# A change to a kernel

A Trainium2 kernel in raw Bass. Each change is traced through the code before it is run; then its result is given, and at the end why.

## The inputs

From the reference program:

~~~python
kernel_name = 'mk_perceiver_d1_seqx_r4_5b818a'
~~~

The reference program's inputs, by name, type and shape:

~~~text
x: float32 [2, 256, 256]
ctx_1024: float32 [2, 4096, 256]
L0_xattn_w_q: float32 [256, 1024]
L0_xattn_w_k: float32 [256, 1024]
L0_xattn_w_v: float32 [256, 1024]
L0_xattn_w_o: float32 [1024, 256]
L0_attn_wq: float32 [256, 256]
L0_attn_wk: float32 [256, 256]
L0_attn_wv: float32 [256, 256]
L0_attn_wo: float32 [256, 256]
L0_ffn_Wg: float32 [256, 8]
L0_ffn_bg: float32 [8]
L0_ffn_W1: float32 [8, 256, 256]
L0_ffn_b1: float32 [8, 256]
L0_ffn_W2: float32 [8, 256, 256]
L0_ffn_b2: float32 [8, 256]
~~~

## The kernel

This version passes the check below. Parts that the changes do not touch are left out, as marked.

~~~python
from contextlib import ExitStack
import concourse.bass as bass
from concourse import mybir
FP32 = mybir.dt.float32
FP16 = mybir.dt.float16
BF16 = mybir.dt.bfloat16
ALU = mybir.AluOpType
ACT = mybir.ActivationFunctionType
AX = mybir.AxisListType
P = 128
B, TQ, TK, D = 2, 256, 4096, 256
T = B * TQ
NT = T // P
NC = D // P
XH, XD = 16, 64
HP = XH // 2
STEPS = HP * B
SLOTS = TK // P
KCH = TK // 512
CS = 512 // P
WS = 16.0
XSCALE = XD ** -0.5 / WS
MS = 256.0
# ... lines 24 to 29 stand in the diff
MX = 3
PK = 5
PV = 6
PM = 7
K_AT = {1: 0, 4: 1, 8: 2, 11: 3, 14: 4, 17: 5, 20: 6, 23: 7}
V_AT = {2: 1, 6: 2, 10: 3, 14: 4, 18: 5, 22: 6, 26: 7, 30: 0}
# ... lines 36 to 41 stand in the diff
NV = 4
def perceiver(nc, x, ctx, wq, wk, wv, wo, aq, ak, av, ao, gw, gb, w1, b1, w2, b2, out):
    stack = ExitStack()
    def sb(name, shape, dt=FP32):
        return stack.enter_context(nc.sbuf_tensor(name, shape, dt))
    def sem(name):
        return stack.enter_context(nc.semaphore(name))
    with stack:
        ps = stack.enter_context(nc.psum_tensor("ps", [P, 8, 512], FP32))
# ... lines 51 to 56 left out
        v_sb = sb("v_sb", [P, NV, CS, P])
# ... lines 58 to 74 left out
        ident = sb("ident", [P, P])
# ... lines 76 to 84 left out
        lo32 = ctx_lo[:, :, :, :].rearrange("p b c k -> p (b c k)").bitcast(FP32)
        w1_sb = hi32[:, 0:4096].rearrange("p (e c n) -> p e c n", e=E, c=NC)
        w2_sb = hi32[:, 4096:8192].rearrange("p (e c n) -> p e c n", e=E, c=NC)
        a_raw = lo32[:, 0:2048].rearrange("p (w t n) -> p w t n", w=4, t=NC)
        aqk_T = lo32[:, 2048:4096].rearrange("p (w c h d) -> p w c h d", w=2, c=NC, h=SH)
        avo_T = lo32[:, 4096:5120].rearrange("p (w c n) -> p w c n", w=2, c=NC)
        k1_32 = k1[:, :, :, :].rearrange("p b h k -> p (b h k)").bitcast(FP32)
# ... lines 92 to 125 stand in the diff
        s_wqk = [sem("s_wqk0"), sem("s_wqk1")]
        s_wv = [sem("s_wv0"), sem("s_wv1")]
        s_wo = [sem("s_wo0"), sem("s_wo1")]
        s_k2 = [sem("s_k2a"), sem("s_k2b")]
        s_ln = sem("s_ln")
# ... lines 131 to 142 left out
        s_v = sem("s_v")
# ... lines 144 to 147 left out
        s_sum = sem("s_sum")
# ... lines 149 to 155 left out
        s_red = sem("s_red")
# ... lines 157 to 162 left out
        s_ya = sem("s_ya")
        s_ps = sem("s_ps")
        s_aw = sem("s_aw")
        s_ew = sem("s_ew")
        s_small = sem("s_small")
        s_out = sem("s_out")
        s_tc = sem("s_tc")
        s_vec = sem("s_vec")
        s_vone = sem("s_vone")
        s_at = sem("s_at")
        s_ac = sem("s_ac")
        s_y = sem("s_y")
        s_x1 = sem("s_x1")
        s_qk = sem("s_qk")
# ... lines 177 to 192 stand in the diff
        s_ge = sem("s_ge")
        s_bt = sem("s_bt")
        s_bc = sem("s_bc")
# ... lines 196 to 198 left out
        s_dv = sem("s_dv")
# ... lines 200 to 212 left out
        def first_step(hp, b):
            return isinstance(hp, int) and hp == 0 and b == 0
# ... lines 215 to 227 stand in the diff
            sp.dma_start(w1_sb.rearrange("p e c n -> p (e c) n"),
                         w1.rearrange("e (c p) n -> p (e c) n", p=P)).then_inc(s_ew, 16)
# ... lines 230 to 273 stand in the diff
                    for t in range(NT):
# ... lines 275 to 300 stand in the diff
                if i >= 2:
                    pe.wait_ge(s_qx, i - 1)
                for c in range(NC):
                    mm = pe.matmul(ps[:, bank, :],
                                   aqk_T[:, w, c, 4 * g:4 * g + 4, :].rearrange("p h d -> p (h d)"),
                                   xnT[:, c, :], start=(c == 0), stop=(c == NC - 1))
                mm.then_inc(s_qk, 1)
            def lengths(i):
# ... lines 309 to 356 stand in the diff
            for t in range(NT):
                for c in range(NC):
                    mm = pe.matmul(ps[:, t, 0:D], xnT[:, c, t * P:(t + 1) * P], avo_T[:, 1, c, :],
                                   start=(c == 0), stop=(c == NC - 1))
                mm.then_inc(s_y, 1)
            pe.wait_ge(s_small, 64)
            pe.transpose(ps[:, 7, 0:E * NC], b1_raw[:, :], ident[0:E * NC, 0:E * NC]).then_inc(s_bt, 1)
            pe.wait_ge(s_ln, 3 * LN)
# ... lines 365 to 374 left out
            pe.wait_ge(s_x1, NT)
            pe.wait_ge(s_bc, 1)
            def hidden(i):
# ... lines 378 to 382 left out
                                   xnT[:, c, :], start=(c == 0), stop=(c == NC - 1))
                mm.then_inc(s_h, 1)
# ... lines 385 to 391 stand in the diff
                pe.wait_ge(s_hm, i + 1)
                for t in range(NT):
                    mm = pe.matmul(ps[:, t, 0:D], hid_m[:, i % 2, t * P:(t + 1) * P],
                                   w2_sb[:, e, it, :], start=False, stop=(i == E * NC - 1))
                mm.then_inc(s_y, 1)
            pe.wait_ge(s_g, 10)
# ... lines 398 to 404 stand in the diff
            for i in range(E * NC + 1):
                if i < E * NC:
                    hidden(i)
                if i >= 1:
                    outer(i - 1)
        def root_of_variance(act, part):
# ... lines 411 to 426 stand in the diff
                    nc.scalar.activation(xnT[:, c, :], ps[:, bank + c, :], ACT.Copy).then_inc(s_xc, 1)
            root_of_variance(act, 1)
            take_xnT(NC, 4)
            act.wait_ge(s_vp, NT)
            act.wait_ge(s_vone, 2)
            for t in range(NT):
# ... lines 433 to 439 stand in the diff
                    act.wait_ge(s_nm, i - 1)
                nc.scalar.activation(square[:, i % 2, :], ps[:, 4 + i % 2, :], ACT.Square) \
                    .then_inc(s_sq, 1)
            def rows(i):
                w, g = divmod(i, 4)
                act.wait_ge(s_nm, i + 1)
                if w == 0:
                    nc.scalar.activation(qx[:, g, :], ps[:, 4 + i % 2, :], ACT.Identity,
                                         bias=vecs[:, 1:2]).then_inc(s_qx, 1)
                else:
                    nc.scalar.activation(kx[:, g, :], ps[:, 4 + i % 2, :], ACT.Identity,
                                         bias=vecs[:, 0:1], scale=vecs[:, 4:5]).then_inc(s_qx, 1)
            for i in range(9):
                if i < 8:
# ... lines 454 to 476 stand in the diff
            nc.scalar.activation(b1_T[:, :], ps[:, 7, 0:E * NC], ACT.Copy).then_inc(s_bc, 1)
            take_xnT(3 * NC, 4)
            act.wait_ge(s_g, 2)
# ... lines 480 to 485 stand in the diff
                if i >= 2:
# ... lines 487 to 492 stand in the diff
                    dve.wait_ge(s_y, count(t))
# ... lines 494 to 551 stand in the diff
                return v.unsqueeze(2).to_broadcast([P, NT, E])
            dve.wait_ge(s_gl, 1)
            logits = ps[:, 6, 0:NT * E].rearrange("p (t e) -> p t e", e=E)
            nc.vector.tensor_reduce(gs[:, 0, :], logits, AX.X, ALU.max).then_inc(s_g, 1)
            dve.wait_ge(s_g, 1)
            nc.vector.tensor_tensor(lg[:, :, :], logits, per_token(gs[:, 0, :]), ALU.subtract) \
                .then_inc(s_g, 1)
            dve.wait_ge(s_ge, 1)
            nc.vector.tensor_reduce(gs[:, 1, :], ge[:, :, :], AX.X, ALU.add).then_inc(s_g, 1)
            dve.wait_ge(s_g, 3)
            nc.vector.reciprocal(gs[:, 1, :], gs[:, 1, :]).then_inc(s_g, 1)
            dve.wait_ge(s_g, 4)
            nc.vector.tensor_tensor(lg[:, :, :], ge[:, :, :], per_token(gs[:, 1, :]), ALU.mult) \
                .then_inc(s_g, 1)
            dve.wait_ge(s_g, 5)
            nc.vector.tensor_reduce(gs[:, 2, :], lg[:, :, :], AX.X, ALU.max).then_inc(s_g, 1)
            dve.wait_ge(s_g, 6)
# ... lines 569 to 575 stand in the diff
            nc.vector.tensor_reduce(gs[:, 3, :], best[:, :, :], AX.X, ALU.max).then_inc(s_g, 1)
            dve.wait_ge(s_g, 9)
            nc.vector.tensor_tensor(best[:, :, :], best[:, :, :], per_token(gs[:, 3, :]),
                                    ALU.is_equal).then_inc(s_g, 1)
            for i in range(E * NC):
# ... lines 581 to 583 left out
                if i >= 2:
                    dve.wait_ge(s_y, NT + i - 1)
                nc.vector.tensor_tensor(hid_m[:, i % 2, :], hid[:, i % 2, :], ps[:, 6 + e % 2, :],
                                        ALU.mult).then_inc(s_hm, 1)
# ... lines 588 to 590 left out
        def _(sp):
# ... lines 592 to 600 left out
            def load_wo(par, hp):
                sp.dma_start(wo_raw[:, par, :], wo[bass.ds(hp * P, P), :]).then_inc(s_wo[par], 16)
            def copy_k2(n, par):
                for half in range(2):
                    sp.wait_ge(s_kh, n * (2 * KCH) + KCH * (half + 1))
                    keys = slice(half * (TK // 2), (half + 1) * (TK // 2))
                    for h in range(2):
                        rows = slice(64 * h, 64 * h + 64)
                        sp.dma_start(k2[rows, par, h, keys], k1[rows, par, h, keys]) \
                            .then_inc(s_k2[half], 16)
            sp.dma_start(x_sb[:, :, :], x.rearrange("b (t p) c -> p (b t) c", p=P)).then_inc(s_x, 16)
            chunks = ctx.rearrange("b (n p t) c -> (b n) p t c", p=P, t=8)
            for n in range(8):
                if n >= 2:
                    sp.wait_ge(s_tp, 4 * (n - 1))
                sp.dma_start(stage[:, n % 2, :, :], chunks[n, :, :, :]).then_inc(s_ctx[n % 2], 16)
# ... lines 617 to 646 left out
        def _(pe):
# ... lines 648 to 749 left out
            def pv(g, s, n):
# ... lines 751 to 753 left out
                if s % CS == 0:
                    pe.wait_ge(s_vc, n * KCH + s // CS + 1)
# ... lines 756 to 760 left out
            def step(hp, b):
                n, more, first = step_of(hp, b), prepares(hp, b), first_step(hp, b)
                for s in range(SLOTS):
# ... lines 764 to 778 left out
                    elif s in V_AT and more:
                        project_v(0, n + 1, 1 - b)
                    if s == SUM_AT and not first:
# ... lines 782 to 787 stand in the diff
            pe.wait_ge(s_xc, NC)
            pe.wait_ge(s_tl, 16)
            project_q(0, 0)
            for j in range(KCH):
# ... lines 792 to 811 left out
            pe.wait_ge(s_ya, STEPS - 1)
# ... lines 813 to 816 left out
        def _(act):
            def split_k(n, par):
                act.wait_ge(s_wqk[par], load_count(n, par, 32))
                at_least(act, s_k, (n - 1) * KCH)
                nc.scalar.activation(wk_hi[:, par, :, :], wqk_raw[:, par, 1, :, :], ACT.Copy,
                                     scale=WS).then_inc(s_wkh, 1)
            def split_v(n, par):
                act.wait_ge(s_wv[par], load_count(n, par, 16))
                at_least(act, s_v, (n - 1) * KCH)
                nc.scalar.activation(wv_hi[:, par, :, :], wv_raw[:, par, :, :], ACT.Copy,
                                     scale=WS).then_inc(s_wvh, 1)
# ... lines 828 to 834 left out
            def take_k(j, n, par):
                act.wait_ge(s_k, n * KCH + j + 1)
                for h in range(2):
                    rows = slice(64 * h, 64 * h + 64)
                    nc.scalar.activation(k1[rows, par, h, 512 * j:512 * (j + 1)], ps[rows, PK, :],
                                         ACT.Copy).then_inc(s_kh, 1)
            def take_v(j, n):
                act.wait_ge(s_v, n * KCH + j + 1)
                nc.scalar.activation(v_sb[:, j % NV, :, :],
                                     ps[:, PV, :].rearrange("p (t n) -> p t n", t=CS),
                                     ACT.Copy).then_inc(s_vc, 1)
            def take_max(n, par):
                act.wait_ge(s_mt, n + 1)
                nc.scalar.activation(q2[64:P, par, 0, :], ps[64:P, PM, 0:TQ], ACT.Copy,
                                     scale=1.0 / MS)
                nc.scalar.activation(q2[0:64, par, 1, :], ps[0:64, PM, 0:TQ], ACT.Copy,
                                     scale=1.0 / MS).then_inc(s_mr, 1)
            def context(n):
                for g in range(4 * n, 4 * n + 4):
                    c, half = divmod(g % 4, 2)
# ... lines 855 to 858 left out
            def step(hp, b):
                n, more = step_of(hp, b), prepares(hp, b)
                for s in range(SLOTS):
# ... lines 862 to 866 left out
                    nc.scalar.activation(probs[:, s % NP, :, :],
                                         ps[:, SC + s % 2, :].rearrange("p (h q) -> p h q", h=2),
                                         ACT.Exp, scale=XSCALE).then_inc(s_exp, 1)
# ... lines 870 to 877 left out
                    elif s in V_AT and more:
                        take_v(0, n + 1)
                    if s == SPLIT_K_AT and not (isinstance(hp, int) and hp == HP - 1):
# ... lines 881 to 886 stand in the diff
                nc.scalar.activation(xnT[:, c, :], ps[:, MX + c, :], ACT.Copy).then_inc(s_xc, 1)
# ... lines 888 to 909 left out
        def _(dve):
            def layernorm(part):
                done = [LN * part]
                def link(i):
                    done[0] += 1
                    i.then_inc(s_ln, 1)
                    dve.wait_ge(s_ln, done[0])
# ... lines 917 to 923 left out
                dve.wait_ge(s_sd, part + 1)
# ... lines 925 to 984 left out
            def normalise(n):
                dve.wait_ge(s_sum, n + 1)
                nc.vector.reciprocal(o_rec[:, :], ps[:, PM, 0:TQ]).then_inc(s_rs, 1)
                dve.wait_ge(s_or, n + 1)
                dve.wait_ge(s_rs, n + 1)
                at_least(dve, s_yx, n)
                nc.vector.tensor_tensor(o_norm[:, :], o_raw[:, :], o_rec[:, :], ALU.mult) \
                    .then_inc(s_on, 1)
            def add_output(n, par):
# ... lines 994 to 996 left out
                nc.vector.tensor_tensor(rows, rows, ps[:, PM, :], ALU.add).then_inc(s_ya, 1)
            def step(hp, b):
                n, more, first = step_of(hp, b), prepares(hp, b), first_step(hp, b)
# ... lines 1000 to 1032 left out
            maxima(NU - 2, 0)
            maxima(NU - 1, 0)
            take_max(0)
# ... lines 1036 to 1041 stand in the diff
                step(hp, 0)
                step(hp, 1)
            step(HP - 1, 0)
            step(HP - 1, 1)
            take_output(STEPS - 1, STEPS * SLOTS - 1)
            normalise(STEPS - 1)
            add_output(STEPS - 1, 1)
            dve.wait_ge(s_ya, STEPS)
            tail_dve(dve, layernorm)
        @block.gpsimd
        def _(pool):
            nc.gpsimd.memset(ident[:, :], 0.0).then_inc(s_const, 1)
            nc.gpsimd.memset(sixteen[:, :], WS).then_inc(s_const, 1)
            pool.wait_ge(s_const, 2)
            nc.gpsimd.affine_select(out=ident[:, :], in_=ident[:, :], compare_op=ALU.not_equal,
                                    fill=1.0, base=0, pattern=[[-1, P]], channel_multiplier=1) \
                .then_inc(s_const, 1)
# ... lines 1059 to 1070 stand in the diff
                    else:
                        pool.wait_ge(s_ps, summed(n, s - 2))
                    nc.gpsimd.tensor_tensor(total, pairs[0] if s == 3 else total,
                                            pairs[s // 2 % (NP // 2)], ALU.add).then_inc(s_ps, 1)
            step(0, 0)
# ... lines 1076 to 1101 left out
~~~

## The check

Each version is built for the chip and then run in the instruction-level simulator with its race detector on. The run must end, and the outputs must be finite and agree with the reference within bounds. A version can fail by a data race, a semaphore race, a deadlock, NaN or inf, wrong values, a read of memory that it has not written, or a refusal by the build. The simulator fills memory that was never written with NaN and refuses most reads of bytes that still belong to an earlier tile.

## Change 1, to the kernel above

~~~diff
--- before.py
+++ after.py
@@ -24,6 +24,9 @@
 SH, SD = 16, 16
 E, F = 8, 256
 EPS = 1e-5
+IQ = 7
+DV = 7
+TC = 10
 LN = 9
 SC = 0
 ACC = 2
@@ -36,6 +39,8 @@
 MAX_AT = {3: 0, 5: 1, 6: 2, 7: 3, 10: 4, 11: 5, 13: 6, 15: 7, 16: 8, 18: 9, 19: 10, 21: 11, 22: 12,
           24: 13, 25: 14, 27: 15}
 Q_AT, SUM_AT, Y_AT, M_AT = 0, 5, 9, 30
+TURN_AT = {20: 0, 23: 1, 27: 2, 29: 3}
+TURN_BANK = (MX, MX + 1, PK, MX)
 SPLIT_K_AT, SPLIT_V_AT = 16, 12
 NU = 2 * KCH
 NP = 8
@@ -92,34 +97,42 @@
         k2_32 = k2[:, :, :, :].rearrange("p b h k -> p (b h k)").bitcast(FP32)
         qx = k1_32[:, 0:2048].rearrange("p (g t) -> p g t", g=4)
         kx = k1_32[:, 2048:4096].rearrange("p (g t) -> p g t", g=4)
-        dq = k1_32[:, 4096:6144].rearrange("p (g t) -> p g t", g=4)
-        dk = k1_32[:, 6144:8192].rearrange("p (g t) -> p g t", g=4)
-        ratio = k2_32[:, 0:2048].rearrange("p (n h q) -> p n h q", n=2, h=4)
-        root0 = k2_32[:, 2048:4096].rearrange("p (n h q) -> p n h q", n=2, h=4)
-        root2 = k2_32[:, 4096:6144].rearrange("p (n h q) -> p n h q", n=2, h=4)
-        square = k2_32[:, 6144:7168].rearrange("p (n t) -> p n t", n=2)
+        rq = k1_32[:, 4096:6144].rearrange("p (g t) -> p g t", g=4)
+        rk = k1_32[:, 6144:8192].rearrange("p (g t) -> p g t", g=4)
+        square = lo32[:, 5120:6144].rearrange("p (n t) -> p n t", n=2)
+        inv = lo32[:, 6144:6656]
+        inv_t = lo32[:, 6656:7168]
         p32 = probs[:, :, :, :].rearrange("p n h q -> p (n h q)")
-        weight = p32[:, 0:4096].rearrange("p (n k h q) -> p n k h q", n=2, k=2, h=4)
+        ratio = lo32[:, 0:4096].rearrange("p (n k h q) -> p n k h q", n=2, k=2, h=4)
+        root = p32[:, 0:4096].rearrange("p (n k h q) -> p n k h q", n=2, k=2, h=4)
+        weight = k2_32[:, 0:8192].rearrange("p (g k h q) -> p g k h q", g=4, k=2, h=4)
+        o_T = lo32[:, 5120:5632].rearrange("p (n q) -> p n q", n=2)
         hid = k2_32[:, 0:1024].rearrange("p (n t) -> p n t", n=2)
         hid_m = k2_32[:, 1024:2048].rearrange("p (n t) -> p n t", n=2)
         s32 = psums[:, :, :, :, :].rearrange("p b h k q -> p (b h k q)")
-        vx = s32[:, 0:NT * SH * (SD + 1)].rearrange("p (t h d) -> p t h d", t=NT, h=SH)
-        orec = s32[:, 1536:1600].rearrange("p (b t h) -> p b t h", b=B, t=2)
-        sel = sb("sel", [P, 3, P])
+        vx = s32[:, 0:2048].rearrange("p (t h d) -> p t h d", t=NT, h=SH)
+        orec = sb("orec", [P, B, 2, SH])
+        sel = sb("sel", [P, 2, P])
+        head_rows = sb("head_rows", [P, 4])
+        gather = sb("gather", [P, 240])
+        place = sb("place", [P, 4, P])
         vecs = sb("vecs", [P, 6])
-        sel_e = sb("sel_e", [E, E, P])
+        rvec = sb("rvec", [P, 10])
         ones1 = sb("ones1", [1, P])
         rank = sb("rank", [P, NT, E])
         gw_sb = sb("gw_sb", [P, NC, E])
         gb_sb = sb("gb_sb", [1, E])
-        b1_raw = sb("b1_raw", [E * NC, P])
         b1_T = sb("b1_T", [P, E * NC])
-        b2_sb = sb("b2_sb", [E, D])
         lg = sb("lg", [P, NT, E])
         ge = sb("ge", [P, NT, E])
         best = sb("best", [P, NT, E])
+        sel_b = sb("sel_b", [E, E, P], BF16)
         gs = sb("gs", [P, 4, NT])
-        best_T = sb("best_T", [E, T])
+        v32 = v_sb[:, :, :, :].rearrange("p n s d -> p (n s d)")
+        best_T = v32[0:E, 0:T]
+        best_b = v32[0:E, T:T + T // 2].bitcast(BF16)
+        b2_sb = v32[0:E, 768:768 + D]
+        b1_raw = v32[0:E * NC, 1024:1024 + P]
         s_const = sem("s_const")
         s_x = sem("s_x")
         s_ctx = [sem("s_ctx0"), sem("s_ctx1")]
@@ -177,16 +190,22 @@
         s_sq = sem("s_sq")
         s_nm = sem("s_nm")
         s_qx = sem("s_qx")
-        s_dx = sem("s_dx")
+        s_sl = sem("s_sl")
+        s_iq = sem("s_iq")
+        s_pl = sem("s_pl")
+        s_pq = sem("s_pq")
+        s_pk = sem("s_pk")
         s_vp = sem("s_vp")
         s_vx = sem("s_vx")
         s_dd = sem("s_dd")
         s_rt = sem("s_rt")
         s_r2 = sem("s_r2")
         s_ra = sem("s_ra")
-        s_iv = sem("s_iv")
+        s_lg = sem("s_lg")
         s_wt = sem("s_wt")
         s_o = sem("s_o")
+        s_oe = sem("s_oe")
+        s_ot = sem("s_ot")
         s_on2 = sem("s_on2")
         s_gl = sem("s_gl")
         s_g = sem("s_g")
@@ -215,13 +234,11 @@
         def prepares(hp, b):
             return not (isinstance(hp, int) and hp == HP - 1 and b == B - 1)
         def attn_units():
-            return [((b * 4 + g) * 2 + kt, b, g, kt) for b in range(B) for g in range(4)
-                    for kt in range(2)]
+            return [(((b * 4 + g) * 2 + kt) * 2 + jj, b * 4 + g, b, g, kt, jj) for b in range(B)
+                    for g in range(4) for kt in range(2) for jj in range(2)]
         def tail_sp(sp):
             sp.dma_start(gw_sb[:, :, :], gw.rearrange("(c p) e -> p c e", p=P)).then_inc(s_small, 16)
             sp.dma_start(gb_sb[:, :], gb.rearrange("(a e) -> a e", a=1)).then_inc(s_small, 16)
-            sp.dma_start(b1_raw[:, :], b1.rearrange("e (i p) -> (e i) p", p=P)).then_inc(s_small, 16)
-            sp.dma_start(b2_sb[:, :], b2).then_inc(s_small, 16)
             sp.wait_ge(s_v, (STEPS - 1) * KCH)
             for i, w in enumerate((aq, ak, av, ao)):
                 sp.dma_start(a_raw[:, i, :, :], w.rearrange("(t p) n -> p t n", p=P)).then_inc(s_aw, 16)
@@ -230,44 +247,89 @@
             sp.wait_ge(s_v, STEPS * KCH)
             sp.dma_start(w2_sb.rearrange("p e c n -> p (e c) n"),
                          w2.rearrange("e (c p) n -> p (e c) n", p=P)).then_inc(s_ew, 16)
+            sp.wait_ge(s_sum, STEPS)
+            sp.dma_start(b1_raw[:, :], b1.rearrange("e (i p) -> (e i) p", p=P)).then_inc(s_small, 16)
+            sp.dma_start(b2_sb[:, :], b2).then_inc(s_small, 16)
             sp.wait_ge(s_x1, 2 * NT)
             sp.dma_start(out.rearrange("b (t p) c -> p (b t) c", p=P), x_sb[:, :, :]).then_inc(s_out, 16)
             sp.wait_ge(s_out, 16)
-        def tail_pool(pool):
-            nc.gpsimd.memset(sel[:, :, :], 0.0).then_inc(s_tc, 1)
-            nc.gpsimd.memset(sel_e[:, :, :], 0.0).then_inc(s_tc, 1)
+        def tail_constants(pool):
+            for i, tile in enumerate((sel[:, :, :], sel_b[:, :, :], gather[:, :], place[:, :, :])):
+                nc.gpsimd.memset(tile, 0.0).then_inc(s_tc, 1)
+                pool.wait_ge(s_tc, i + 1)
             nc.gpsimd.memset(ones1[:, :], 1.0).then_inc(s_tc, 1)
-            pool.wait_ge(s_tc, 3)
-            for i, r in enumerate((16, 17, 0)):
-                nc.gpsimd.memset(sel[:, i, r:P:32], 1.0).then_inc(s_tc, 1)
-                pool.wait_ge(s_tc, 4 + 3 * i)
-                nc.gpsimd.affine_select(out=sel[:, i, r:P:32], in_=sel[:, i, r:P:32],
-                                        compare_op=ALU.is_ge, fill=0.0, base=0, pattern=[[-32, 4]],
-                                        channel_multiplier=1).then_inc(s_tc, 1)
-                pool.wait_ge(s_tc, 5 + 3 * i)
-                nc.gpsimd.affine_select(out=sel[:, i, r:P:32], in_=sel[:, i, r:P:32],
-                                        compare_op=ALU.is_ge, fill=0.0, base=15, pattern=[[32, 4]],
-                                        channel_multiplier=-1).then_inc(s_tc, 1)
-                pool.wait_ge(s_tc, 6 + 3 * i)
-            nc.gpsimd.affine_select(out=sel_e[:, :, :], in_=sel_e[:, :, :], compare_op=ALU.not_equal,
+            done = 5
+            nc.gpsimd.memset(head_rows[:, :], 1.0).then_inc(s_tc, 1)
+            for base, step, mult in ((0, -32, 1), (15, 32, -1)):
+                done += 1
+                pool.wait_ge(s_tc, done)
+                nc.gpsimd.affine_select(out=head_rows[:, :], in_=head_rows[:, :],
+                                        compare_op=ALU.is_ge, fill=0.0, base=base,
+                                        pattern=[[step, 4]], channel_multiplier=mult) \
+                    .then_inc(s_tc, 1)
+            pool.wait_ge(s_tc, done + 1)
+            for i, r in enumerate((16, 17)):
+                nc.gpsimd.tensor_copy(sel[:, i, r:P:32], head_rows[:, :])
+            nc.gpsimd.tensor_copy(gather[:, 112:128].rearrange("p (j r) -> p j r", r=4),
+                                  head_rows[:, :].unsqueeze(2).to_broadcast([P, 4, 4]))
+            for g in range(4):
+                nc.gpsimd.tensor_tensor(
+                    place[:, g, :].rearrange("p (j r) -> p j r", r=32)[:, :, 0:4],
+                    ident[:, 16 * g:16 * g + 16].rearrange("p (j r) -> p j r", r=4),
+                    ident[:, 64 + 16 * g:80 + 16 * g].rearrange("p (j r) -> p j r", r=4), ALU.add)
+            nc.gpsimd.affine_select(out=sel_b[:, :, :], in_=sel_b[:, :, :], compare_op=ALU.not_equal,
                                     fill=1.0, base=0, pattern=[[-1, E], [0, P]],
                                     channel_multiplier=1).then_inc(s_tc, 1)
+            pool.wait_ge(s_tc, done + 2)
             for e in range(E):
                 i = nc.gpsimd.memset(rank[:, :, e], float(E - e))
             i.then_inc(s_tc, 1)
+        def zero_rows(pool):
             pool.wait_ge(s_v, (STEPS - 1) * KCH)
             for w in range(2):
                 for c in range(NC):
                     i = nc.gpsimd.memset(aqk_T[:, w, c, :, SD:32], 0.0)
             i.then_inc(s_vone, 1)
+        def tail_pool(pool):
             pool.wait_ge(s_sum, STEPS)
             for t in range(NT):
-                i = nc.gpsimd.memset(vx[:, t, :, SD:SD + 1], 1.0)
+                nc.gpsimd.memset(vx[:, t, :, SD:SD + 1], 1.0)
+                i = nc.gpsimd.memset(vx[:, t, :, SD + 1:32], 0.0)
             i.then_inc(s_vone, 1)
-            for i in range(len(attn_units())):
-                pool.wait_ge(s_r2, i + 1)
-                nc.gpsimd.tensor_tensor(root2[:, i % 2, :, :], root0[:, i % 2, :, :],
-                                        root2[:, i % 2, :, :], ALU.add).then_inc(s_ra, 1)
+            for gg in range(8):
+                pool.wait_ge(s_r2, gg + 1)
+                if gg >= 4:
+                    pool.wait_ge(s_o, gg - 3)
+                nc.gpsimd.tensor_tensor(
+                    weight[:, gg % 4, :, :, :].rearrange("p k h q -> p (k h q)"),
+                    root[:, gg % 2, :, :, :].rearrange("p k h q -> p (k h q)"),
+                    ratio[:, gg % 2, :, :, :].rearrange("p k h q -> p (k h q)"),
+                    ALU.add).then_inc(s_ra, 1)
+        def turn_weights(pe, w):
+            if w == 0:
+                pe.wait_ge(s_aw, 4 * 16)
+                pe.wait_ge(s_red, STEPS * NU)
+            if w == 3:
+                pe.wait_ge(s_ac, 1)
+            for c in range(NC):
+                for t in range(NC):
+                    mm = pe.transpose(ps[:, TURN_BANK[w], (NC * c + t) * P:(NC * c + t + 1) * P],
+                                      a_raw[:, w, t, c * P:(c + 1) * P], ident[:, :])
+            mm.then_inc(s_at, 1)
+        def take_turned(act, w):
+            act.wait_ge(s_at, w + 1)
+            if w < 2:
+                if w == 0:
+                    act.wait_ge(s_vone, 1)
+                nc.scalar.activation(
+                    aqk_T[:, w, :, :, 0:SD].rearrange("p c h d -> p (c h) d"),
+                    ps[:, TURN_BANK[w], :].rearrange("p (h d) -> p h d", d=SD),
+                    ACT.Copy).then_inc(s_ac, 1)
+            else:
+                if w == 2:
+                    act.wait_ge(s_v, STEPS * KCH)
+                nc.scalar.activation(avo_T[:, w - 2, :, :].rearrange("p c n -> p (c n)"),
+                                     ps[:, TURN_BANK[w], :], ACT.Copy).then_inc(s_ac, 1)
         def tail_pe(pe):
             def transposes(src, bank):
                 for c in range(NC):
@@ -275,26 +337,17 @@
                         mm = pe.transpose(ps[:, bank + c, t * P:(t + 1) * P],
                                           src[:, t, c * P:(c + 1) * P], ident[:, :])
                     mm.then_inc(s_xt, 1)
-            pe.wait_ge(s_aw, 4 * 16)
+            pe.wait_ge(s_ln, 2 * LN)
+            pe.wait_ge(s_ac, 4)
             pe.wait_ge(s_or, STEPS)
-            for w in range(4):
-                for c in range(NC):
-                    for t in range(NC):
-                        mm = pe.transpose(ps[:, w, (NC * c + t) * P:(NC * c + t + 1) * P],
-                                          a_raw[:, w, t, c * P:(c + 1) * P], ident[:, :])
-                mm.then_inc(s_at, 1)
-            pe.wait_ge(s_ln, 2 * LN)
-            pe.wait_ge(s_ya, STEPS)
             transposes(xn, 4)
             pe.wait_ge(s_xc, 2 * NC)
-            pe.wait_ge(s_ac, 4)
             for t in range(NT):
                 for c in range(NC):
                     mm = pe.matmul(ps[:, t, 0:D], xnT[:, c, t * P:(t + 1) * P], avo_T[:, 0, c, :],
                                    start=(c == 0), stop=(c == NC - 1))
                 mm.then_inc(s_vp, 1)
-            pe.wait_ge(s_tc, 14)
-            pe.wait_ge(s_vone, 1)
+            pe.wait_ge(s_tc, TC)
             def qk(i):
                 w, g = divmod(i, 4)
                 bank = 4 + i % 2
@@ -309,48 +362,69 @@
                 w, g = divmod(i, 4)
                 pe.wait_ge(s_sq, i + 1)
                 pe.matmul(ps[:, 4 + i % 2, :], sel[:, w, :], square[:, i % 2, :],
-                          start=False, stop=True, skip_group_check=True)
-                if i >= 2:
-                    pe.wait_ge(s_dx, i - 1)
-                pe.matmul(ps[:, 6 + i % 2, :], sel[:, 2, :], square[:, i % 2, :],
-                          start=True, stop=True).then_inc(s_nm, 1)
+                          start=False, stop=True, skip_group_check=True).then_inc(s_nm, 1)
+                mm = pe.matmul(ps[:, 6, :], gather[:, 112 - 16 * i:240 - 16 * i], square[:, i % 2, :],
+                               start=(i == 0), stop=(i == 7))
+                mm.then_inc(s_sl, 1)
             for i in range(9):
                 if i < 8:
                     qk(i)
                 if i >= 1:
                     lengths(i - 1)
+            pe.wait_ge(s_iq, IQ)
+            pe.wait_ge(s_qx, 8)
+            for g in range(4):
+                for w in range(2):
+                    if g >= 1:
+                        pe.wait_ge((s_pq, s_pk)[w], g)
+                    rows = slice(64 * w, 64 * w + 64)
+                    pe.matmul(ps[:, 4 + w, :], place[rows, g, :], inv[rows, :],
+                              start=True, stop=True).then_inc(s_pl, 1)
             pe.wait_ge(s_vx, NT)
-            def distances(i, b, g, kt):
-                if i == 0:
-                    pe.wait_ge(s_qx, 8)
-                    pe.wait_ge(s_dx, 8)
-                else:
-                    pe.wait_ge(s_rt, 3 * i)
+            def distances(m, b, g, kt, jj):
+                if m == 0:
+                    pe.wait_ge(s_pq, 4)
+                    pe.wait_ge(s_pk, 4)
+                if m >= 2:
+                    pe.wait_ge(s_rt, 2 * (m - 1))
                 keys = slice((2 * b + kt) * P, (2 * b + kt + 1) * P)
-                for half, left, right in ((0, kx, qx), (1, dk, dq)):
-                    for j in range(4):
+                for half, left, right in ((0, kx, qx), (1, rk, rq)):
+                    for j in (2 * jj, 2 * jj + 1):
                         mm = pe.matmul(ps[:, j, half * TQ:(half + 1) * TQ],
                                        left[32 * j:32 * j + 32, g, keys],
                                        right[32 * j:32 * j + 32, g, b * TQ:(b + 1) * TQ],
                                        start=True, stop=True)
                 mm.then_inc(s_dd, 1)
-            def average(i, b, g):
-                pe.wait_ge(s_wt, i + 1)
-                for j in range(4):
-                    for t in range(2):
-                        for kt in range(2):
-                            col = (4 * g + j) * (SD + 1)
-                            mm = pe.matmul(ps[:, 4 + 2 * b + t, col:col + SD + 1],
-                                           weight[:, g % 2, kt, j, t * P:(t + 1) * P],
-                                           vx[:, 2 * b + kt, 4 * g + j, :],
-                                           start=(kt == 0), stop=(kt == 1))
+            def average(gg, b, g):
+                pe.wait_ge(s_wt, gg + 1)
+                if gg >= 2:
+                    pe.wait_ge(s_oe, gg - 1)
+                for kt in range(2):
+                    for j in range(4):
+                        mm = pe.matmul(ps[32 * j:32 * j + 32, 4 + gg % 2, 0:TQ],
+                                       vx[:, 2 * b + kt, 4 * g + j, :], weight[:, g, kt, j, :],
+                                       start=(kt == 0), stop=(kt == 1))
                 mm.then_inc(s_o, 1)
-            units = attn_units()
-            for n, (i, b, g, kt) in enumerate(units):
-                distances(i, b, g, kt)
-                if i >= 2 and kt == 0:
-                    average(i - 1, *units[n - 1][1:3])
-            average(15, B - 1, 3)
+            def turn_average(gg, b, g):
+                pe.wait_ge(s_oe, gg + 1)
+                if gg == 4:
+                    pe.wait_ge(s_on2, 1)
+                for t in range(2):
+                    mm = pe.transpose(ps[:, 6 + t, g * P:(g + 1) * P], o_T[:, gg % 2, t * P:(t + 1) * P],
+                                      ident[:, :])
+                mm.then_inc(s_ot, 1)
+            for m, gg, b, g, kt, jj in attn_units():
+                distances(m, b, g, kt, jj)
+                if b == 1 and kt == 1 and jj == 1:
+                    average(g, 0, g)
+                    if g >= 1:
+                        turn_average(g - 1, 0, g - 1)
+            turn_average(3, 0, 3)
+            for g in range(4):
+                average(4 + g, 1, g)
+                if g >= 1:
+                    turn_average(3 + g, 1, g - 1)
+            turn_average(7, 1, 3)
             pe.wait_ge(s_on2, B)
             transposes(xn, 0)
             pe.wait_ge(s_xc, 3 * NC)
@@ -385,7 +459,7 @@
                 if it == 0:
                     if e >= 2:
                         pe.wait_ge(s_hm, NC * (e - 1))
-                    pe.matmul(ps[:, 6 + e % 2, :], sel_e[:, e, :], best_T[:, :],
+                    pe.matmul(ps[:, 6 + e % 2, :], sel_b[:, e, :], best_b[:, :],
                               start=True, stop=True).then_inc(s_bt, 1)
             def outer(i):
                 e, it = divmod(i, NC)
@@ -398,7 +472,7 @@
             for t in range(NT):
                 mm = pe.transpose(ps[0:E, 7, t * P:(t + 1) * P], best[:, t, :], ident[:, :])
             mm.then_inc(s_bt, 1)
-            pe.wait_ge(s_bc, 2)
+            pe.wait_ge(s_bc, 3)
             for t in range(NT):
                 pe.matmul(ps[:, t, 0:D], best_T[:, t * P:(t + 1) * P], b2_sb[:, :],
                           start=True, stop=False)
@@ -411,16 +485,6 @@
             act.wait_ge(s_ln, LN * part + 3)
             nc.scalar.activation(rstd[:, :], var[:, :], ACT.Sqrt).then_inc(s_sd, 1)
         def tail_act(act):
-            act.wait_ge(s_at, 2)
-            act.wait_ge(s_vone, 1)
-            for w in range(2):
-                nc.scalar.activation(
-                    aqk_T[:, w, :, :, 0:SD].rearrange("p c h d -> p (c h) d"),
-                    ps[:, w, :].rearrange("p (h d) -> p h d", d=SD), ACT.Copy).then_inc(s_ac, 1)
-            act.wait_ge(s_at, 4)
-            for w in range(2):
-                nc.scalar.activation(avo_T[:, w, :, :].rearrange("p c n -> p (c n)"), ps[:, 2 + w, :],
-                                     ACT.Copy).then_inc(s_ac, 1)
             def take_xnT(base, bank):
                 act.wait_ge(s_xt, base + NC)
                 for c in range(NC):
@@ -433,7 +497,6 @@
                 nc.scalar.activation(vx[:, t, :, 0:SD],
                                      ps[:, t, 0:D].rearrange("p (h d) -> p h d", d=SD),
                                      ACT.Copy).then_inc(s_vx, 1)
-            act.wait_ge(s_vec, 1)
             def squares(i):
                 act.wait_ge(s_qk, i + 1)
                 if i >= 2:
@@ -454,23 +517,31 @@
                     squares(i)
                 if i >= 1:
                     rows(i - 1)
-            def roots(i):
-                act.wait_ge(s_rt, 3 * i + 3)
-                if i >= 2:
-                    act.wait_ge(s_wt, i - 1)
-                nc.scalar.activation(root0[:, i % 2, :, :], ratio[:, i % 2, :, :], ACT.Sqrt, scale=2.0)
-                nc.scalar.activation(root2[:, i % 2, :, :], ratio[:, i % 2, :, :], ACT.Sqrt, scale=2.0,
-                                     bias=vecs[:, 5:6]).then_inc(s_r2, 1)
-            def weights(i, g, kt):
-                act.wait_ge(s_iv, i + 1)
-                if i >= 4 and kt == 0:
-                    act.wait_ge(s_o, i // 2 - 1)
-                nc.scalar.activation(weight[:, g % 2, kt, :, :], root0[:, i % 2, :, :], ACT.Square) \
-                    .then_inc(s_wt, 1)
-            units = attn_units()
-            for n, (i, b, g, kt) in enumerate(units):
-                roots(i)
-                weights(i, g, kt)
+            for g in range(4):
+                act.wait_ge(s_pl, 2 * g + 1)
+                nc.scalar.activation(rq[:, g, :], ps[:, 4, :], ACT.Copy).then_inc(s_pq, 1)
+            def flat(v):
+                return v.rearrange("p k h q -> p (k h q)")
+            def roots(gg):
+                act.wait_ge(s_rt, 8 * (gg + 1))
+                if gg >= 2:
+                    act.wait_ge(s_ra, gg - 1)
+                nc.scalar.activation(flat(root[:, gg % 2, :, :, :]), flat(ratio[:, gg % 2, :, :, :]),
+                                     ACT.Sqrt, scale=2.0)
+                nc.scalar.activation(flat(ratio[:, gg % 2, :, :, :]), flat(ratio[:, gg % 2, :, :, :]),
+                                     ACT.Sqrt, scale=2.0, bias=vecs[:, 5:6]).then_inc(s_r2, 1)
+            def weights(gg, g):
+                act.wait_ge(s_ra, gg + 1)
+                nc.scalar.activation(flat(weight[:, g, :, :, :]), flat(weight[:, g, :, :, :]),
+                                     ACT.Ln).then_inc(s_lg, 1)
+                act.wait_ge(s_lg, gg + 1)
+                nc.scalar.activation(flat(weight[:, g, :, :, :]), flat(weight[:, g, :, :, :]),
+                                     ACT.Exp, scale=-2.0).then_inc(s_wt, 1)
+            for b in range(B):
+                for g in range(4):
+                    roots(4 * b + g)
+                for g in range(4):
+                    weights(4 * b + g, g)
             take_xnT(2 * NC, 0)
             root_of_variance(act, 2)
             act.wait_ge(s_bt, 1)
@@ -480,6 +551,7 @@
             nc.scalar.activation(ge[:, :, :], lg[:, :, :], ACT.Exp).then_inc(s_ge, 1)
             act.wait_ge(s_bt, 2)
             nc.scalar.activation(best_T[:, :], ps[0:E, 7, :], ACT.Copy).then_inc(s_bc, 1)
+            nc.scalar.activation(best_b[:, :], ps[0:E, 7, :], ACT.Copy).then_inc(s_bc, 1)
             act.wait_ge(s_bc, 1)
             for i in range(E * NC):
                 act.wait_ge(s_h, i + 1)
@@ -487,6 +559,37 @@
                     act.wait_ge(s_hm, i - 1)
                 nc.scalar.activation(hid[:, i % 2, :], ps[:, 4 + i % 2, :], ACT.Gelu,
                                      bias=b1_T[:, i:i + 1]).then_inc(s_hg, 1)
+        def row_vectors(dve):
+            done = [0]
+            def link(i):
+                done[0] += 1
+                i.then_inc(s_dv, 1)
+                dve.wait_ge(s_dv, done[0])
+            def ones_at(out, columns):
+                return nc.vector.tensor_reduce(out, columns, AX.XY if len(columns.shape) > 2 else AX.X,
+                                               ALU.add)
+            for i, r in enumerate((16, 17)):
+                ones_at(vecs[:, i:i + 1], ident[:, r:P:32])
+            ones_at(vecs[:, 3:4], ident[:, :].rearrange("p (j d) -> p j d", d=32)[:, :, 0:SD])
+            nc.vector.memset(vecs[:, 5:6], 2.0)
+            for r in range(4):
+                ones_at(rvec[:, r:r + 1], ident[:, r:P:4])
+            ones_at(rvec[:, 4:5], ident[:, 0:64])
+            link(ones_at(rvec[:, 5:6], ident[:, 64:P]))
+            nc.vector.tensor_scalar(vecs[:, 4:5], vecs[:, 3:4], -3.0, 1.0, ALU.mult, ALU.add)
+            r0, r1, r2, r3, rq_, rk_ = (rvec[:, i:i + 1] for i in range(6))
+            sign, value, first, temp = (rvec[:, i:i + 1] for i in range(6, 10))
+            nc.vector.tensor_tensor(first, r0, r1, ALU.add)
+            link(nc.vector.tensor_tensor(temp, r2, r3, ALU.add))
+            nc.vector.tensor_scalar(value, rk_, 1e6, rq_, ALU.mult, ALU.add).then_inc(s_vec, 1)
+            dve.wait_ge(s_vec, 1)
+            link(nc.vector.tensor_tensor(value, value, temp, ALU.mult))
+            link(nc.vector.tensor_tensor(temp, r2, r3, ALU.subtract))
+            link(nc.vector.tensor_tensor(sign, rk_, rq_, ALU.subtract))
+            link(nc.vector.tensor_tensor(temp, temp, sign, ALU.mult))
+            link(nc.vector.tensor_tensor(sign, r0, r1, ALU.subtract))
+            nc.vector.tensor_tensor(sign, sign, temp, ALU.add).then_inc(s_vec, 1)
+            assert done[0] == DV
         def tail_dve(dve, layernorm):
             def residual(part, count):
                 for t in range(NT):
@@ -494,58 +597,60 @@
                     nc.vector.tensor_tensor(x_sb[:, t, :], x_sb[:, t, :], ps[:, t, 0:D], ALU.add) \
                         .then_inc(s_x1, 1)
                 dve.wait_ge(s_x1, NT * (part + 1))
-            dve.wait_ge(s_const, 5)
-            for i, r in enumerate((16, 17, 0)):
-                nc.vector.tensor_reduce(vecs[:, i:i + 1], ident[:, r:P:32], AX.X, ALU.add)
-            nc.vector.tensor_reduce(vecs[:, 3:4], ident[:, :].rearrange("p (j d) -> p j d", d=32)
-                                    [:, :, 0:SD], AX.XY, ALU.add).then_inc(s_dv, 1)
-            nc.vector.memset(vecs[:, 5:6], 2.0)
-            dve.wait_ge(s_dv, 1)
-            nc.vector.tensor_scalar(vecs[:, 4:5], vecs[:, 3:4], -3.0, 1.0, ALU.mult, ALU.add) \
-                .then_inc(s_vec, 1)
             layernorm(1)
-            for i in range(8):
-                w, g = divmod(i, 4)
-                dve.wait_ge(s_nm, i + 1)
-                if i == 0:
-                    dve.wait_ge(s_vec, 1)
-                nc.vector.tensor_scalar((dq, dk)[w][:, g, :], ps[:, 6 + i % 2, :], -1.0,
-                                        vecs[:, 2:3], ALU.mult, ALU.add).then_inc(s_dx, 1)
-            def ratios(i):
-                dve.wait_ge(s_dd, i + 1)
-                if i >= 2:
-                    dve.wait_ge(s_r2, i - 1)
-                nc.vector.tensor_scalar(ratio[:, i % 2, :, :], ps[:, 0:4, TQ:2 * TQ], 1e-6, None,
-                                        ALU.max).then_inc(s_rt, 1)
-                dve.wait_ge(s_rt, 3 * i + 1)
-                nc.vector.reciprocal(ratio[:, i % 2, :, :], ratio[:, i % 2, :, :]).then_inc(s_rt, 1)
-                dve.wait_ge(s_rt, 3 * i + 2)
-                nc.vector.scalar_tensor_tensor(ratio[:, i % 2, :, :], ps[:, 0:4, 0:TQ], 0.0,
-                                               ratio[:, i % 2, :, :], ALU.max, ALU.mult) \
+            done = [0]
+            def link(i):
+                done[0] += 1
+                i.then_inc(s_iq, 1)
+                dve.wait_ge(s_iq, done[0])
+            dve.wait_ge(s_sl, 8)
+            link(nc.vector.tensor_scalar(inv, ps[:, 6, :], -1.0, 1.0, ALU.mult, ALU.add))
+            link(nc.vector.tensor_scalar(inv_t, inv, 0.0, 1e-18, ALU.is_equal, ALU.mult))
+            link(nc.vector.tensor_tensor(inv, inv, inv_t, ALU.add))
+            link(nc.vector.reciprocal(inv, inv))
+            link(nc.vector.tensor_scalar(inv, inv, rvec[:, 6:7], 0.0, ALU.mult, ALU.max))
+            link(nc.vector.tensor_scalar(inv_t, inv, 0.0, rvec[:, 7:8], ALU.is_gt, ALU.mult))
+            link(nc.vector.scalar_tensor_tensor(inv, inv, rvec[:, 8:9], inv_t, ALU.mult, ALU.add))
+            for g in range(4):
+                dve.wait_ge(s_pl, 2 * g + 2)
+                nc.vector.tensor_copy(rk[:, g, :], ps[:, 5, :]).then_inc(s_pk, 1)
+            def ratios(m, gg, kt, jj):
+                dve.wait_ge(s_dd, m + 1)
+                if kt == 0 and jj == 0 and gg >= 2:
+                    dve.wait_ge(s_ra, gg - 1)
+                heads = slice(2 * jj, 2 * jj + 2)
+                part = ratio[:, gg % 2, kt, heads, :]
+                nc.vector.tensor_scalar(part, ps[:, heads, 0:TQ], 0.0, None, ALU.max) \
                     .then_inc(s_rt, 1)
-            def inverses(i):
-                dve.wait_ge(s_ra, i + 1)
-                nc.vector.reciprocal(root0[:, i % 2, :, :], root2[:, i % 2, :, :]).then_inc(s_iv, 1)
-            def normalise(b, base):
-                dve.wait_ge(s_o, 4 * (b + 1))
-                o = ps[:, 4 + 2 * b:6 + 2 * b, 0:SH * (SD + 1)].rearrange("p t (h d) -> p t h d", h=SH)
+                dve.wait_ge(s_rt, 2 * m + 1)
+                nc.vector.scalar_tensor_tensor(part, ps[:, heads, TQ:2 * TQ], 1e6, part,
+                                               ALU.min, ALU.mult).then_inc(s_rt, 1)
+            def take_average(gg):
+                dve.wait_ge(s_o, gg + 1)
+                if gg >= 2:
+                    dve.wait_ge(s_ot, gg - 1)
+                nc.vector.tensor_copy(o_T[:, gg % 2, :], ps[:, 4 + gg % 2, 0:TQ]).then_inc(s_oe, 1)
+            def normalise(b):
+                dve.wait_ge(s_ot, 4 * (b + 1))
+                o = ps[:, 6:8, :].rearrange("p t (h d) -> p t h d", h=SH)
                 for t in range(2):
                     i = nc.vector.reciprocal(orec[:, b, t, :], o[:, t, :, SD])
                 i.then_inc(s_dv, 1)
-                dve.wait_ge(s_dv, base + 1)
+                dve.wait_ge(s_dv, DV + b + 1)
                 for t in range(2):
                     i = nc.vector.tensor_tensor(
                         xn[:, 2 * b + t, :].rearrange("p (h d) -> p h d", h=SH), o[:, t, :, 0:SD],
                         orec[:, b, t, :].unsqueeze(2).to_broadcast([P, SH, SD]), ALU.mult)
                 i.then_inc(s_on2, 1)
-            ratios(0)
-            for i in range(16):
-                if i + 1 < 16:
-                    ratios(i + 1)
-                inverses(i)
-                if i == 9:
-                    normalise(0, 1)
-            normalise(1, 2)
+            for m, gg, b, g, kt, jj in attn_units():
+                ratios(m, gg, kt, jj)
+                if b == 1 and kt == 0 and jj == 0 and g >= 1:
+                    take_average(g - 1)
+            take_average(3)
+            normalise(0)
+            for gg in range(4, 8):
+                take_average(gg)
+            normalise(1)
             residual(0, lambda t: t + 1)
             layernorm(2)
             def per_token(v):
@@ -569,7 +674,7 @@
             nc.vector.tensor_tensor(best[:, :, :], lg[:, :, :], per_token(gs[:, 2, :]), ALU.is_equal) \
                 .then_inc(s_g, 1)
             dve.wait_ge(s_g, 7)
-            dve.wait_ge(s_tc, 14)
+            dve.wait_ge(s_tc, TC)
             nc.vector.tensor_tensor(best[:, :, :], best[:, :, :], rank[:, :, :], ALU.mult) \
                 .then_inc(s_g, 1)
             dve.wait_ge(s_g, 8)
@@ -782,6 +887,8 @@
                         sums(n - 1, 1 - b, n + 1 if more else None)
                     if s == Y_AT and not first:
                         project_o(n - 1, 1 - b)
+                    if s in TURN_AT and not more:
+                        turn_weights(pe, TURN_AT[s])
             transposes_x()
             for n in range(4):
                 transposes_ctx(n)
@@ -881,6 +988,8 @@
                         split_k(n + 2, b)
                     if s == SPLIT_V_AT and more:
                         split_v(n + 1, 1 - b)
+                    if s in TURN_AT and not more:
+                        take_turned(act, TURN_AT[s])
             root_of_variance(act, 0)
             act.wait_ge(s_xt, NC)
             for c in range(NC):
@@ -1036,6 +1145,8 @@
             split_k(1, 1)
             for n in range(4, 8):
                 context(n)
+            dve.wait_ge(s_const, 5)
+            row_vectors(dve)
             step(0, 0)
             step(0, 1)
             with dve.Fori(1, HP - 1) as hp:
@@ -1059,12 +1170,16 @@
             for h in range(2):
                 pool.wait_ge(s_const, 3 + h)
                 nc.gpsimd.memset(k2[64 - 64 * h:P - 64 * h, :, h, :], MS).then_inc(s_const, 1)
+            pool.wait_ge(s_const, 5)
+            tail_constants(pool)
             def step(hp, b):
                 n = step_of(hp, b)
                 total = psums[:, b, :, :, :].rearrange("p k h q -> p (k h q)")
                 pairs = [probs[:, i:i + 2, :, :].rearrange("p k h q -> p (k h q)")
                          for i in range(0, NP, 2)]
                 for s in range(3, SLOTS, 2):
+                    if s == 5 and not prepares(hp, b):
+                        zero_rows(pool)
                     pool.wait_ge(s_exp, slot_of(hp, b, s) + 1)
                     if s == 3:
                         at_least(pool, s_sum, n - 1)
~~~

### Trace

1. Diff in order.
- Constants IQ, DV, TC, TURN_AT, TURN_BANK (banks 3, 4, 5, 3).
- Views: rq/rk in k1_32; square, inv, inv_t, o_T, ratio in lo32; root in p32; weight over k2_32; vx padded to 32 columns. New tiles orec, head_rows, gather, place, rvec, sel_b. best_T, b2_sb, b1_raw move into v_sb, and best_b is a new view there.
- Semaphores: s_dx, s_iv go; s_sl, s_iq, s_pl, s_pq, s_pk, s_lg, s_oe, s_ot come.
- SP: b1/b2 loads move behind s_sum.
- Pool: constants before step 0, zero_rows in the last step, root+ratio adds.
- PE/ACT: weight transposes move into the last step (s_at, s_ac); tail rewritten in 32 half-units and 8 groups.
- DVE: row_vectors early, inv chain, ratios, take_average, normalise.

2. Space. Removed per partition: sel_e 4096, best_T 2048, b2 1024, b1 512, one sel plane 512 bytes. Added: place 2048, sel_b 2048, gather 960, orec 256, rvec 40, head_rows 16. The total falls.

3. s_tc. Four memsets give 1..4, ones1 5, head_rows 6. The loop waits 6, selects to 7, waits 7, selects to 8; then wait 8, sel_b select 9, wait 9, rank 10. TC = 10, and both waiters use it. The writes into sel, gather and place carry no increment, but rank's memsets follow them on the Pool queue, and each core's share of them precedes its share of rank. Closed.

4. row_vectors. `link` calls: rvec 5, temp, value, temp, sign, temp, sign = 7 = DV; normalise waits 8 and 9. The ACT wait on s_vec is removed; who orders `vecs[:, 1:2]`? ACT waits s_ln of part 1 in root_of_variance, raised by DVE long after vecs was written and after waits on later DVE completions. Closed.

5. Weight turning. lo32 0:4096 is batch 0 of ctx_lo and 4096:8192 batch 1. a_raw and aqk_T lie in batch 0, and s_v >= (STEPS-1)*KCH means the last batch-0 step has finished its V. avo_T lies in batch 1; `if w == 2: act.wait_ge(s_v, STEPS * KCH)` covers it. Can that be met at slot 27? V chunk 7 is projected at slot 26, so PE has issued it. Bank 3 for w=3 waits s_ac 1. Banks 3 and 4 wait s_red STEPS*NU, one per maximum unit if the unseen lines count that way. Bank 5 was last filled by K chunk 7 in the step before; ACT's take_k precedes the exps that PE has since waited on, and DVE's take_k, which also reads the bank, is covered by PE's wait on s_kl at slot 0. PE's slot 20 waits s_aw 64, from SP at its former place; SP's earlier waits are left out.

6. s_vone: zero_rows at s == 5 gives 1, tail_pool gives 2; take_turned waits 1, vx copies wait 2. vx is 4*16*32 = 2048 columns, exactly psums' B*2*2*256.

7. Square reuse. s_nm now sits on the sel matmul, and the gather matmul reads the same square afterwards. May squares(i) overwrite while gather(i-2) reads? squares(i) also waits s_qk i+1, and qk(i) is issued after lengths(i-2). The Trainium skill's tensor page says matmuls complete in program order, so gather(i-2) is finished. Closed by `act.wait_ge(s_qk, i + 1)`.

8. Gather. The slice starts at 112-16i, so ones columns 112..127 land on output rows 16i..16i+15: i=0 gives 0..15, i=7 slice 0:128 gives 112..127. Bank 6 accumulates from i=0 to i=7, and nothing else writes it then. DVE reads it after s_sl 8.

9. inv values. Seven links = IQ. Row r=0 holds max(1/(1-s),0), r=1 max(-1/(1-s),0), r=2 and 3 indicators, with signs swapped between q and k and 1e6 on k. The dot product gives 1/(dk*dq) for equal signs and 1e6 for opposite ones; `ALU.min` 1e6 reproduces the old max(den, 1e-6). The zero guard gives at most 1e18, whose square 1e36 is finite in fp32. place puts row 16g+4j+r at 32j+r. s_pl is 2g+1 for ACT, 2g+2 for DVE; banks 4 and 5 are reclaimed by s_pq, s_pk.

10. Distances. m=0 waits s_pq and s_pk 4; m=2 waits s_rt 2 (ratios 0); m=31 waits 60 (ratios 29). Units two apart share the bank pair. roots(gg) waits 8(gg+1) = four units times two. ratios reuse waits s_ra gg-1, and the Pool add is the last reader of both ratio and root. Weight slots: Pool gg=4 waits s_o 1.

11. Weights are (sqrt(2r)+sqrt(2r+2)) to the power -2 by Ln and Exp, the same as reciprocal and square.

12. Average. Four j groups are open in one bank at once, each with start at kt=0. Does one clear another's bits? The Trainium skill's PSUM page makes the zero region bank × written quadrants; outputs 32j..32j+31 are different quadrants. Closed.

13. Deadlock. PE at m=19 does average(0), needing s_wt 1: ACT's roots 0..3 and weights 0 need only b=0 work. DVE ratios(24) waits s_ra 5: Pool 4 needs roots(4) (s_rt 40, units 16..19) and s_o 1, both earlier. PE m=23 turn_average(0) needs s_oe 1, from DVE after ratios(20), which waits s_ra 4. DVE after ratios(28) take_average(2) needs s_o 3, given at m=27. m=31 turn_average(2) needs s_oe 3, already issued. Late phase: turn_average(4) needs s_on2 1; normalise(0) needs s_ot 4 from turn_average(3), before it. average(5) needs s_oe 4, take_average(4) s_o 5 and s_ot 3. No cycle.

14. Averages' layout. The transpose puts column 128g+32j+d = head*32+d, matching normalise's 32-wide split, denominator at SD. o_T shares square's bytes, free since s_sl 8. Banks 6 and 7 for batch 1 wait s_on2 1.

15. v32 tenants: columns 0:512, 512:768, 768:1024, 1024:1152 of 2048 fp32, disjoint. Loads wait s_sum STEPS; s_small still totals 64. best_b is the third s_bc and PE waits 3. sel_b and best_b are both BF16, and the 0/1 values are exact. hid over weight group 0 comes after every average.

16. The dropped s_ya wait in tail_pe is covered by s_ln 2*LN, raised after DVE's own s_ya STEPS wait.

17. Forecast: no fault found. The riskiest access is the gather read of square without its own wait, closed by s_qk; the remaining doubt lies in unseen SP waits and s_red counting.

Verdict before the run: it passes the check (chance of passing: 80 in 100).

### Result

The version passed the check.

## Why change 1 passed

A near version deadlocked:

~~~text
DeadlockException: Deadlock detected!
simulate(): machine quiescent with 41 timeline(s) still parked — deadlock:
  core 0 I-193: parked on SemWait { wait: SyncWait { sync_type: semaphore, id: 125, ant_name: Some("s_v"), wait_mode: sem_ge_imm, wait_value: Some(128), wait_reg: None }, receive_overhead_ns: 0 }
  core 0 I-4196: parked on SemWait { wait: SyncWait { sync_type: semaphore, id: 135, ant_name: Some("s_exp"), wait_mode: sem_ge_imm, wait_value: Some(502), wait_reg: None }, receive_overhead_ns: 29 }
~~~

From that version to this one:

~~~diff
--- before.py
+++ after.py
@@ -285,5 +285,5 @@
                 i = nc.gpsimd.memset(rank[:, :, e], float(E - e))
             i.then_inc(s_tc, 1)
-        def tail_pool(pool):
+        def zero_rows(pool):
             pool.wait_ge(s_v, (STEPS - 1) * KCH)
             for w in range(2):
@@ -291,4 +291,5 @@
                     i = nc.gpsimd.memset(aqk_T[:, w, c, :, SD:32], 0.0)
             i.then_inc(s_vone, 1)
+        def tail_pool(pool):
             pool.wait_ge(s_sum, STEPS)
             for t in range(NT):
@@ -1178,4 +1179,6 @@
                          for i in range(0, NP, 2)]
                 for s in range(3, SLOTS, 2):
+                    if s == 5 and not prepares(hp, b):
+                        zero_rows(pool)
                     pool.wait_ge(s_exp, slot_of(hp, b, s) + 1)
                     if s == 3:
~~~

The step most likely to break is ACT's slot 20 of the last step. There `take_turned(act, 0)` runs `act.wait_ge(s_vone, 1)`, and the ACT queue holds its later exps behind that wait. Only Pool's zeroing memsets raise `s_vone` to 1.

In the near version those memsets were in `tail_pool`, after Pool's loop over the last step, and that loop waits on `s_exp` for later slots. Step 15 starts at slot 15*32 = 480. ACT's exp at slot 20 brings `s_exp` to 501. Pool at s = 21 needs 480 + 21 + 1 = 502, the value in the message. I-4196 is therefore Pool or another queue that waits for the exp of slot 21; the message does not name the engine, and it prints two of the 41 parked timelines, so ACT's wait on `s_vone` is read from the code. ACT waits for Pool's memsets, and Pool waits for ACT's exp. The wait on `s_v` for 128 (= `STEPS * KCH`) is a consequence. The last V chunk is projected at slot 26, which PE never reaches; I-193 is likely SP's `w2` load.

In this version, `if s == 5 and not prepares(hp, b): zero_rows(pool)` puts the memsets ahead of the wait for slot 5. Their own wait is for `s_v` 120, which the step before fills, and Pool's waits ahead of them need no exp later than slot 3's. `s_vone` therefore reaches 1 without any later exp. The rule comes from the code: one queue issues in order, so an increment must not stand behind a wait that depends on it.

The trace in hindsight. The deciding line is touched by step 6, "zero_rows at s == 5 gives 1, tail_pool gives 2; take_turned waits 1", but that step only matches counts. Step 5 tests the `s_v` and `s_red` waits and not whether `s_vone` can arrive while ACT stands at slot 20. The "No cycle" of step 13 covers only the tail units, so the risk that the near version shows was passed over rather than closed. Steps 5 and 17 rest on left-out SP waits and `s_red` counting, and step 6 on the left-out shape of `psums`. The pass settles these doubts for the simulator; a chip run is not run.

To carry over. When work moves from a tail into a loop and gains a wait there, find where the other engine raises that semaphore in its own queue, and check that no wait ahead of it needs what the waiting engine issues later.
